# Two normalised attention layers: multi-scale linear, then block-sparse plus linear, with residuals

A Trainium2 kernel in raw Bass, and a series of changes to it. Each change is traced through the code, then its result is given.

Each engine runs its own program inside one `nc.Block()`, and each loops over the batches with `Fori(0, n_batch)`. The sync engine loads `X`, moves convolution pairs and value blocks, and stores `X` to `out`. The tensor engine fills PSUM banks 0 to 3 in numbered items, of which the scalar engine empties the even ones and the vector engine the odd ones, counted by `s_it` and `s_free`. The gpsimd engine clears buffers, builds operands and adds results to `X`. The two layers lay different buffers over the same `arena`, so semaphore thresholds that grow with the batch or the head order the reuse between engines.

## The inputs

The reference program's inputs, by name, type and shape:

~~~text
x: float32 [8, 256, 64, 64]
L0_conv_w_qkv: float32 [768, 256, 1, 1]
L0_conv_w_dw: float32 [768, 1, 5, 5]
L0_conv_w_pw: float32 [768, 8, 1, 1]
L0_conv_w_proj: float32 [256, 512, 1, 1]
L1_conv_qkv_w: float32 [768, 256]
L1_conv_out_w: float32 [256, 256]
L1_conv_proj_lw: float32 [64, 64]
L1_conv_proj_lb: float32 [64]
~~~

## The kernel

This version passes the check below. Parts that the changes do not touch are left out, as marked.

~~~python
from contextlib import ExitStack
import concourse.bass as bass
from concourse import mybir
F32 = mybir.dt.float32
I32 = mybir.dt.int32
U32 = mybir.dt.uint32
ALU = mybir.AluOpType
ACT = mybir.ActivationFunctionType
AX = mybir.AxisListType
P = 128
C, HH, WW = 256, 64, 64
L = HH * WW
KT = C // P
PL, R = 16, 16
PW = R + 1
PAD = PW * PW
CH = 512
NCH = L // CH
NH, D = 4, 64
NBLK = L // D
TOPK = 6
D1 = D + 1
KVW = D + 2 * D1
GN_EPS, ATT_EPS, LIN_EPS = 1e-5, 1e-15, 1e-6
I_QKV, I_CK, I_CV, I_SUM0, I_CQ, I_SUM1, I_ATT0, I_ATT1, I_PROJ, HALF_ITEMS = 0, 24, 32, 40, 58, 66, 82, 98, 114, 130
L0_ITEMS = 2 * HALF_ITEMS
D_ITEMS = KT * NCH
ITEMS = L0_ITEMS + 2 * D_ITEMS
IT = ITEMS // 2
SUM_ITEMS = (18, 16)
PAIRS = 48
PARTS = (1, 2, 0)
TAPS = 72
TP = 16
XADDS = 32
def conv_item(n):
    g, m = n // 24, n % 24
    return g * HALF_ITEMS + (I_CK, I_CV, I_CQ)[m // 8] + m % 8
def count(i, e):
    return (i - e) // 2 + 1
class Order:
    def __init__(self, eng, sem, base, total):
        self.eng, self.sem, self.base, self.total, self.n = eng, sem, base, total, 0
    def after(self, ins):
        self.n += 1
        ins.then_inc(self.sem, 1)
        self.eng.wait_ge(self.sem, self.base + self.n)
    def close(self):
        assert self.n == self.total, (self.n, self.total)
def build(nc, x, w0, taps, wp, w1, wo, lw, lb, consts, out, n_batch):
    with ExitStack() as ctx:
        def sb(name, shape, dt=F32):
            return ctx.enter_context(nc.sbuf_tensor(name, shape, dt))
        def sem(name):
            return ctx.enter_context(nc.semaphore(name))
        W0 = sb("W0", [P, KT, 3 * C])
        WP = sb("WP", [P, 4, C])
        W1 = sb("W1", [P, KT, NH, 3 * D])
        WO = sb("WO", [P, NH, C])
        CST = sb("CST", [P, 2 * P + 4])
        ident, same8 = CST[:, 0:P], CST[:, P:2 * P]
        HALVES = CST[:, 2 * P:2 * P + 2]
        QSC = CST[:, 2 * P + 3:2 * P + 4]
        EPSV = CST[:, 2 * P + 2:2 * P + 3]
        SMALL = 192
        SM = sb("SM", [P, SMALL])
        X = sb("X", [P, KT, L])
        XN = sb("XN", [P, KT, L])
        ARENA = 31098
        arena = sb("arena", [P, ARENA])
        PS = ctx.enter_context(nc.psum_tensor("PS", [P, 8, CH], F32))
        class Region:
            def __init__(self, tensor, size):
                self.t, self.size, self.at = tensor, size, 0
            def take(self, n):
                self.at += n
                assert self.at <= self.size, (self.at, self.size)
                return self.t[:, self.at - n:self.at]
        small = Region(SM, SMALL)
        STATS = small.take(KT * 8 * 6).rearrange("p (k c s) -> p k c s", k=KT, c=8)
        MV = small.take(2 * KT)
        GM = small.take(2 * KT)
        DEV = small.take(KT)
        SQ = small.take(KT)
        VAR = small.take(KT)
        STD = small.take(KT)
        RSTD = small.take(KT)
        NBIAS = small.take(KT)
        KSUM = small.take(2)
        BIAS = small.take(KT)
        LB = small.take(1)
        MX = small.take(8)
        SU = small.take(8)
        RC = small.take(8)
        NM = small.take(2)
        DNQ = small.take(4)
        RNQ = small.take(4)
        MX8 = small.take(8 * NH)
        l0 = Region(arena, ARENA)
        RAW = [l0.take(PL * PAD) for _ in range(3)]
        AGG = [RAW[1][:, 0:L], l0.take(L), l0.take(L)]
        IN = [l0.take(2 * PAD) for _ in range(3)]
        OUTG = [l0.take(2 * 256) for _ in range(3)]
        TW = [l0.take(2 * CH) for _ in range(2)]
        DW = [l0.take(8 * TAPS) for _ in range(2)]
        KTS = [l0.take(2 * P) for _ in range(2)]
        VTS = [l0.take(2 * (P + 1)) for _ in range(2)]
        WN, WD = [l0.take(P) for _ in range(2)], [l0.take(P) for _ in range(2)]
        DN = [l0.take(CH) for _ in range(2)]
        ADD0 = DN
        l1 = Region(arena, ARENA)
        KVB = l1.take(NBLK * KVW)
        kvb = KVB.rearrange("p (m n) -> p m n", m=NBLK)
        QS = l1.take(L)
        OT = l1.take(2 * L)
        VN = [l1.take(8 * D1) for _ in range(2)]
        QBD = [l1.take(4 * P) for _ in range(2)]
        PR = [l1.take(TOPK * D) for _ in range(2)]
        PT = [l1.take(TOPK * D) for _ in range(2)]
        SG = [l1.take(8 * D) for _ in range(2)]
        ON = [l1.take(4 * D) for _ in range(2)]
        KVT = l1.take(D1)
        ADD1 = SG
        XBM = PR[0][:, 0:KT * NBLK].rearrange("p (k n) -> p k n", k=KT)
        QB, KB, SC = PT[0][:, 0:4 * NBLK], PT[1][:, 0:4 * NBLK], PR[1][:, 0:4 * NBLK]
        IDX = sb("IDX", [D, 8 * NH], I32)
        IU = sb("IU", [D, 8 * NH], U32)
        IDXR = l1.take(2 * 8 * NBLK)[0:1, :].bitcast(I32)
        def chunk_of(tile, c):
            f = 2 * c
            oy, ox = f // 8, (f % 4) // 2
            return tile.rearrange("p (f r c) -> p f r c", f=PL, r=PW)[:, f:f + 2, oy:oy + R, ox:ox + R]
        def raw_half(j, h):
            start = h * P + (PL * PAD - 36 * P if h >= 18 else 0)
            return RAW[j][:, start:start + P]
        def agg_half(j, h):
            return AGG[j][:, h * P:(h + 1) * P]
        def planes(ap):
            return ap.rearrange("p (f r c) -> p f r c", f=2, r=R)
        def natural(tile, fy):
            return tile.rearrange("p (r fy c fx) -> p fy fx r c", fy=4, c=R, fx=4)[:, fy]
        def x_planes(kt, c):
            f = 2 * c
            return natural(X[:, kt, :], f // 4)[:, f % 4:f % 4 + 2]
# ... lines 145 to 199 left out
        block = ctx.enter_context(nc.Block())
        def wait_emptied(eng, b, i):
            for e in range(2):
                eng.wait_ge(s_free[e], b * IT + 2 + count(i, e))
        def wait_filled(eng, b, i):
            eng.wait_ge(s_it[i % 2], b * IT + count(i, i % 2))
        def settle(eng):
            eng.sem_inc(s_settled, 1)
        @block.sync
        def _(sp):
            for dst, src in ((W0[:], w0), (WP[:], wp), (W1[:], w1), (WO[0:D], wo), (CST[:], consts),
                             (arena[0:D, 0:P], lw), (LB[0:D, :], lb)):
                sp.dma_start(dst, src).then_inc(s_w, 16)
            with sp.Fori(0, n_batch) as b:
                sp.wait_ge(s_st, b * 32)
                for kt in range(KT):
                    sp.dma_start(X[:, kt, :], x[bass.ds(b, 1), kt].rearrange("o p n -> (o p) n")).then_inc(s_ld, 16)
                def load_taps(t):
                    if t >= 2:
                        sp.wait_ge(s_tw, b * PAIRS + 4 * (t - 1))
                    g, j, hf = t // 6, PARTS[t % 6 // 2], t % 2
                    sp.dma_start(DW[t % 2], taps[j * 2 + g, hf]).then_inc(s_taps[t % 2], 16)
                def load_pair(n):
                    g, j, pr = n // 24, PARTS[n % 24 // 8], n % 8
                    if n % 4 == 0 and 1 <= n // 4 <= 10:
                        load_taps(n // 4 + 1)
                    if n >= 3:
                        wait_filled(sp, b, conv_item(n - 3))
                    if pr == 0:
                        settle(sp)
                        wait_emptied(sp, b, g * HALF_ITEMS + I_QKV + 8 * j + 7)
                    for a in range(2):
                        ch = 8 * (2 * pr + a)
# ... lines 233 to 235 left out
                def store_pair(n):
                    j, pr = PARTS[n % 24 // 8], n % 8
                    i = conv_item(n)
                    sp.wait_ge(s_free[i % 2], b * IT + 2 + count(i, i % 2))
                    for a in range(2):
                        ch = 8 * (2 * pr + a)
                        sp.dma_start(AGG[j][ch:ch + 8, :].rearrange("p (f n) -> p f n", f=PL),
                                     OUTG[n % 3][:, a * 256:(a + 1) * 256]).then_inc(s_og[n % 3], 16)
                load_taps(0)
                load_taps(1)
                for g in range(2):
                    for k in range(24 + 2):
                        if k < 24:
                            load_pair(24 * g + k)
                        if k >= 2:
                            store_pair(24 * g + k - 2)
                sp.wait_ge(s_idx, b + 1)
                sp.wait_ge(s_zero1, b + 1)
                for hp in range(2):
                    if hp == 1:
                        sp.wait_ge(s_one, b * 64 + 32)
                    for hl in range(2):
                        h = 2 * hp + hl
                        sp.dma_start(IDXR[:, hl * 8 * NBLK:(hl + 1) * 8 * NBLK].rearrange("o (n k) -> o n k", k=8),
                                     IDX[:, 8 * h:8 * h + 8]).then_inc(s_ir[hl], 16)
                    with sp.Fori(0, 2) as hl:
                        hd = b * NH + 2 * hp + hl
                        for gr in range(4):
                            sp.wait_ge(s_raw, hd * TP + 4 * (gr + 1))
                            v = VN[gr % 2].rearrange("p (t n) -> p t n", t=8)[:, :, 0:D]
                            blocks = kvb.rearrange("p (t u) n -> p t u n", u=2)[:, 8 * gr:8 * gr + 8]
                            for u in range(2):
                                for half in range(2):
                                    col = D + D1 * half
                                    sp.dma_start(blocks[D * half:D * (half + 1), :, u, col:col + D],
                                                 v[D * u:D * (u + 1)]).then_inc(s_vd[gr % 2], 16)
                sp.wait_ge(s_xp, (b + 1) * XADDS)
                settle(sp)
                sp.wait_ge(s_free[1], b * IT + 2 + count(ITEMS - 1, 1))
                for kt in range(KT):
                    sp.dma_start(out[bass.ds(b, 1), kt].rearrange("o p n -> (o p) n"), X[:, kt, :]).then_inc(s_st, 16)
            sp.wait_ge(s_st, 32 * n_batch)
        @block.gpsimd
        def _(pool):
            pool.wait_ge(s_bias, 2)
            with pool.Fori(0, n_batch) as b:
                pool.wait_ge(s_it[1], b * IT)
                pool.wait_ge(s_xp, b * XADDS)
                settle(pool)
                for j in range(3):
                    pool.memset(RAW[j], 0.0).then_inc(s_zero, 1)
                for s in range(2):
                    pool.memset(VTS[s].rearrange("p (u n) -> p u n", u=2)[:, :, P:P + 1], 1.0).then_inc(s_zero, 1)
                def toeplitz(n):
                    t = n // 4
                    if n % 4 == 0:
                        pool.wait_ge(s_taps[t % 2], b * 96 + 16 * (t // 2 + 1))
# ... lines 293 to 303 left out
                def add_to_x(n, i, buf, target):
                    pool.wait_ge(s_free[0], b * IT + 2 + count(i, 0))
                    pool.tensor_tensor(target, target, buf, ALU.add).then_inc(s_xp, 1)
                for g in range(2):
                    for n in range(24 * g, 24 * g + 24):
# ... lines 309 to 331 left out
                for hp in range(2):
                    with pool.Fori(0, 2) as hl:
                        hd = b * NH + 2 * hp + hl
                        for p in range(TP):
                            sg = SG[p % 2].rearrange("p (u s d) -> p u s d", u=2, s=4)
                            feat = sg[:, :, 1:4:2, :]
                            rc = RC[:, 4 * (p % 2):4 * (p % 2) + 4].rearrange("p (u s) -> p u s", u=2)
                            pool.wait_ge(s_rc, hd * TP + p + 1)
                            pool.tensor_tensor(feat, feat, rc.unsqueeze(3).broadcast_to([P, 2, 2, D]),
                                               ALU.mult).then_inc(s_nrm, 1)
                        pool.wait_ge(s_tbe, (hd + 1) * TP)
                        settle(pool)
                        def spread_q(quad, s):
                            src = QS[:, bass.ds(quad * 4 * D, 4 * D)].rearrange("p (n c) -> p n c", n=4)
                            pool.tensor_tensor(QBD[s].rearrange("p (n h c) -> p n h c", n=4, h=2),
                                               src.unsqueeze(2).broadcast_to([P, 4, 2, D]),
                                               HALVES.unsqueeze(1).unsqueeze(3).broadcast_to([P, 4, 2, D]),
                                               ALU.mult).then_inc(s_qbd, 1)
                        spread_q(0, 0)
                        spread_q(1, 1)
                        with pool.Fori(1, 8) as qq:
                            for s in range(2):
                                pool.wait_ge(s_o, hd * 16 + 2 * qq + (s - 1))
                                settle(pool)
                                spread_q(2 * qq + s, s)
                    for k in range(8):
                        i = 2 * k
                        add_to_x(16 + 8 * hp + k, L0_ITEMS + D_ITEMS * hp + i, ADD1[k % 2],
                                 X[:, i // 8, (i % 8) * CH:(i % 8 + 1) * CH])
        @block.tensor
        def _(pe):
            pe.wait_ge(s_w, 16 * 7)
            for h in range(NH):
# ... lines 365 to 373 left out
            with pe.Fori(0, n_batch) as b:
                def bank(i):
                    return PS[:, i % 4, :]
                def claim(i):
                    pe.wait_ge(s_free[i % 2], b * IT + i // 2 + 1)
                def hand(i, ins):
                    ins.then_inc(s_it[i % 2], 1)
                def group_sums(layer):
                    for k in range(2):
                        pe.wait_ge(s_mv, b * 4 + 2 * layer + 1 + k)
                        nc.tensor.matmul(PS[:, 6, 8 * k:8 * k + (4, 2)[k]], lhsT=same8, rhs=(MV, SQ)[k],
                                         start=True, stop=True).then_inc(s_gm, 1)
# ... lines 386 to 388 left out
                for g in range(2):
# ... lines 390 to 405 left out
                    def kv_sums(src, half, i0):
                        n_items = SUM_ITEMS[src]
                        def add_up(t):
                            i = i0 + t
                            pe.wait_ge(s_free[i % 2], b * IT + 2 + count(i, i % 2))
                            for u in range(2):
                                last = nc.tensor.matmul(PS[:, 4 + src, 0:P + 1], lhsT=KTS[t % 2][:, u * P:(u + 1) * P],
                                                        rhs=VTS[t % 2][:, u * (P + 1):(u + 1) * (P + 1)],
                                                        start=(t == 0 and u == 0), stop=(t == n_items - 1 and u == 1))
                            if t == n_items - 1:
                                last.then_inc(s_kv, 1)
# ... lines 417 to 426 left out
                    def attend(src, i0):
                        pe.wait_ge(s_w2, b * 4 + 2 * g + src + 1)
                        for c in range(NCH):
                            q = chunk_of(RAW[0], c) if src == 0 else AGG[0][:, c * CH:(c + 1) * CH]
                            for i, w in ((i0 + 2 * c, WD[src]), (i0 + 2 * c + 1, WN[src])):
                                claim(i)
                                hand(i, nc.tensor.matmul(bank(i), lhsT=w, rhs=q, start=True, stop=True))
                    def wait_stored(n):
                        for k in range(3):
                            pe.wait_ge(s_og[k], b * 512 + 32 * ((n - k) // 3 + 1))
                    for j in range(3):
                        for c in range(NCH):
                            i = base + I_QKV + 8 * j + c
                            claim(i)
                            for kt in range(KT):
                                last = nc.tensor.matmul(bank(i), lhsT=W0[:, kt, (2 * j + g) * P:(2 * j + g + 1) * P],
                                                        rhs=XN[:, kt, c * CH:(c + 1) * CH],
                                                        start=(kt == 0), stop=(kt == KT - 1))
                            hand(i, last)
# ... lines 446 to 466 left out
                pe.wait_ge(s_xbm, b + 1)
                for h in range(NH):
                    for part in range(2):
                        for kt in range(KT):
                            last = nc.tensor.matmul(PS[0:D, 5 + part, h * NBLK:(h + 1) * NBLK],
                                                    lhsT=W1[:, kt, h, part * D:(part + 1) * D], rhs=XBM[:, kt, :],
                                                    start=(kt == 0), stop=(kt == KT - 1))
                last.then_inc(s_qkb, 1)
                pe.wait_ge(s_qkc, b + 1)
                settle(pe)
                for h in range(NH):
                    cols = slice(h * NBLK, (h + 1) * NBLK)
                    last = nc.tensor.matmul(PS[0:D, 7, cols], lhsT=QB[0:D, cols], rhs=KB[0:D, cols],
                                            start=True, stop=True)
                last.then_inc(s_sc, 1)
                pe.wait_ge(s_sc, b + 1)
                pe.wait_ge(s_zero1, b + 1)
                pe.wait_ge(s_idx, b + 1)
                for hp in range(2):
                    wait_emptied(pe, b, L0_ITEMS + D_ITEMS * hp - 1)
                    settle(pe)
                    with pe.Fori(0, 2) as hl:
                        hd = b * NH + 2 * hp + hl
                        def turn(p):
                            pe.wait_ge(s_nrm, hd * TP + p + 1)
                            if p >= 2:
                                pe.wait_ge(s_tbe, hd * TP + p - 1)
                            sg = SG[p % 2]
                            vn = VN[p // 4 % 2]
                            for u in range(2):
                                k_ck = sg[:, (4 * u + 2) * D:(4 * u + 4) * D]
                                nc.tensor.transpose(PS[:, 2 + p % 2, u * P:(u + 1) * P],
                                                    sg[:, 4 * u * D:(4 * u + 2) * D], ident)
                                nc.tensor.transpose(PS[:, 2 + p % 2, (2 + u) * P:(3 + u) * P], k_ck, ident)
                            for u in range(2):
                                t = 2 * (p % 4) + u
                                last = nc.tensor.matmul(PS[:, 7, 0:D1], lhsT=sg[:, (4 * u + 2) * D:(4 * u + 4) * D],
                                                        rhs=vn[:, t * D1:(t + 1) * D1],
                                                        start=(p == 0 and u == 0), stop=(p == TP - 1 and u == 1))
                            last.then_inc(s_tb, 1)
                        for p in range(TP):
                            if p >= 2:
                                pe.wait_ge(s_raw, hd * TP + p - 1)
                            for u in range(2):
                                t = 2 * p + u
                                for kt in range(KT):
                                    last = nc.tensor.matmul(
                                        PS[:, p % 2, u * 3 * D:(u + 1) * 3 * D], lhsT=XN[:, kt, t * P:(t + 1) * P],
                                        rhs=W1[:, kt, bass.ds(2 * hp + hl, 1), :].rearrange("p o n -> p (o n)"),
                                        start=(kt == 0), stop=(kt == KT - 1))
                            last.then_inc(s_qp, 1)
                            if p >= 1:
                                turn(p - 1)
                        turn(TP - 1)
                        pe.wait_ge(s_tbe, (hd + 1) * TP)
                        for k in range(2):
                            pe.wait_ge(s_vd[k], (hd + 1) * 128)
# ... lines 524 to 526 left out
                        def offsets(n):
                            regs = [pe.value_load(IDXR[:, bass.ds(hl * (8 * NBLK) + n * 8 + j, 1)], min_val=0,
                                                  max_val=(NBLK - 1) * KVW) for j in range(TOPK)]
                            return regs
                        def turn_probs(m, u8):
                            pe.wait_ge(s_p, hd * NBLK + m + 1)
                            pe.wait_ge(s_a, hd * NBLK + m + 1)
                            for j in range(3):
                                last = nc.tensor.transpose(PS[:, 2 + u8 % 2, j * P:(j + 1) * P],
                                                           PR[u8 % 2][:, j * P:(j + 1) * P], ident)
                            last.then_inc(s_t, 1)
                        def apply(m, u8):
                            off = offsets(m)
                            pe.wait_ge(s_pt, hd * NBLK + m + 1)
                            o = PS[:, 4 + u8 // 4, (u8 % 4) * D1:(u8 % 4 + 1) * D1]
                            nc.tensor.matmul(o, lhsT=QBD[u8 // 4][:, (u8 % 4) * P:(u8 % 4 + 1) * P], rhs=KVT,
                                             start=True, stop=False)
                            for j in range(TOPK):
                                last = nc.tensor.matmul(o, lhsT=PT[u8 % 2][:, (j // 2) * P:(j // 2 + 1) * P],
                                                        rhs=KVB[:, bass.ds(off[j] + (D + D1 * (j % 2)), D1)],
                                                        start=False, stop=(j == TOPK - 1))
                            if u8 % 4 == 3:
                                last.then_inc(s_o, 1)
                        def turn_out(quad, s):
                            pe.wait_ge(s_on, hd * 16 + quad + 1)
                            pe.wait_ge(s_one, hd * 16 + quad)
                            for k in range(2):
                                last = nc.tensor.transpose(PS[:, 6, (2 * s + k) * P:(2 * s + k + 1) * P],
                                                           ON[s][:, k * P:(k + 1) * P], ident)
                            last.then_inc(s_ont, 1)
                        def step(n, u8, first, quad):
                            if u8 % 4 == 0:
                                pe.wait_ge(s_qbd, hd * 16 + quad + 1)
                            off = offsets(n)
                            q = QBD[u8 // 4][:, (u8 % 4) * P:(u8 % 4 + 1) * P]
# ... lines 562 to 579 left out
                        turn_out(15, 1)
                        pe.wait_ge(s_one, hd * 16 + 16)
                    for ot in range(KT):
                        for c in range(NCH):
# ... lines 584 to 588 left out
                                                        start=(hh == 0), stop=(hh == 1))
                            hand(i, last)
        def empty_half(eng, e, b, g, copy, relu, between):
            base = g * HALF_ITEMS
            def conv(i0, n0, op):
                for pr in range(8):
                    i, n = i0 + pr, n0 + pr
                    if i % 2 == e:
                        wait_filled(eng, b, i)
                        eng.wait_ge(s_og[n % 3], b * 512 + 32 * (n // 3))
                        op(OUTG[n % 3], PS[:, i % 4, :]).then_inc(s_free[e], 1)
            def turned(i0, n_items):
                for t in range(n_items):
                    i = i0 + t
                    if i % 2 == e:
                        wait_filled(eng, b, i)
                        relu(KTS[t % 2], PS[:, i % 4, 0:2 * P])
                        copy(VTS[t % 2].rearrange("p (u n) -> p u n", u=2)[:, :, 0:P],
                             PS[:, i % 4, 2 * P:4 * P].rearrange("p (u n) -> p u n", u=2)).then_inc(s_free[e], 1)
            eng.wait_ge(s_zero, b * 6 + 5 + g)
            for j in range(3):
                for c in range(NCH):
                    i = base + I_QKV + 8 * j + c
                    if i % 2 == e:
                        wait_filled(eng, b, i)
                        copy(chunk_of(RAW[j], c), planes(PS[:, i % 4, :])).then_inc(s_free[e], 1)
            conv(base + I_CK, 24 * g, copy)
            conv(base + I_CV, 24 * g + 8, copy)
            turned(base + I_SUM0, SUM_ITEMS[0])
            between(0)
            conv(base + I_CQ, 24 * g + 16, relu)
            turned(base + I_SUM1, SUM_ITEMS[1])
            between(1)
        def x_chunk(layer, i):
            if layer == 0:
                return x_planes(i // NCH, i % NCH)
            return X[:, i // NCH, (i % NCH) * CH:(i % NCH + 1) * CH]
        def norm_chunk(layer, kt, q):
            if layer == 0:
                return (XN[:, kt, :].rearrange("p (fy fx r c) -> p fy fx r c", fy=4, fx=4, r=R)[:, q],
                        natural(X[:, kt, :], q))
            cols = slice(q * L // 4, (q + 1) * L // 4)
            return XN[:, kt, cols], X[:, kt, cols]
        @block.scalar
        def _(act):
            def copy(o, i):
                return nc.scalar.activation(o, i, ACT.Copy)
            def relu(o, i):
                return nc.scalar.activation(o, i, ACT.Relu)
            act.wait_ge(s_wo, 1)
            for h in range(NH):
                last = copy(WO[D:P, h, :], PS[D:P, h // 2, (h % 2) * C:(h % 2 + 1) * C])
            last.then_inc(s_bias, 1)
            act.sem_inc(s_free[0], 2)
            with act.Fori(0, n_batch) as b:
                def normalise(layer):
                    act.wait_ge(s_var, b * 2 + layer + 1)
                    nc.scalar.activation(STD, VAR, ACT.Sqrt).then_inc(s_std, 1)
                    act.wait_ge(s_rstd, b * 2 + layer + 1)
                    for q in range(4):
                        dst, src = norm_chunk(layer, 1, q)
                        nc.scalar.activation(dst, src, ACT.Identity, bias=NBIAS[:, 1:2],
                                             scale=RSTD[:, 1:2]).then_inc(s_xna, 1)
                def chunk_for_pool(n, i, buf, bias):
                    wait_filled(act, b, i)
                    if n % 8 >= 2:
                        act.wait_ge(s_xp, b * XADDS + n - 1)
                    nc.scalar.activation(buf, PS[:, i % 4, :], ACT.Identity, bias=bias).then_inc(s_free[0], 1)
                normalise(0)
                for g in range(2):
                    empty_half(act, 0, b, g, copy, relu, lambda src: None)
                    act.wait_ge(s_xp, b * XADDS + 8 * g)
                    for src, i0 in enumerate((I_ATT0, I_ATT1)):
                        for c in range(NCH):
                            i = g * HALF_ITEMS + i0 + 2 * c
                            wait_filled(act, b, i)
                            act.wait_ge(s_free[1], b * IT + 2 + count(i - 3, 1))
                            nc.scalar.activation(DN[c % 2], PS[:, i % 4, :], ACT.Copy,
                                                 bias=ATT_EPS).then_inc(s_free[0], 1)
                    act.wait_ge(s_free[1], b * IT + 2 + count(g * HALF_ITEMS + I_PROJ - 1, 1))
                    for k in range(8):
                        chunk_for_pool(8 * g + k, g * HALF_ITEMS + I_PROJ + 2 * k, ADD0[k % 2], 0.0)
                normalise(1)
                act.wait_ge(s_qkb, b + 1)
                copy(QB[0:D, :], PS[0:D, 5, 0:4 * NBLK])
                copy(KB[0:D, :], PS[0:D, 6, 0:4 * NBLK]).then_inc(s_qkc, 1)
                act.wait_ge(s_zero1, b + 1)
                for hp in range(2):
                    act.wait_ge(s_xp, b * XADDS + 16 + 8 * hp)
                    settle(act)
                    with act.Fori(0, 2) as hl:
                        hd = b * NH + 2 * hp + hl
                        def store_turned(p):
                            act.wait_ge(s_tb, hd * TP + p + 1)
                            copy(kvb[:, 4 * p:4 * p + 4, 0:D],
                                 PS[:, 2 + p % 2, 2 * P:4 * P].rearrange("p (m n) -> p m n", m=4))
                            nc.scalar.activation(QS[:, p * 2 * P:(p + 1) * 2 * P], PS[:, 2 + p % 2, 0:2 * P], ACT.Copy,
                                                 scale=QSC).then_inc(s_tbe, 1)
                        for p in range(TP):
                            act.wait_ge(s_qp, hd * TP + p + 1)
                            if p % 4 == 0:
                                act.wait_ge(s_vd[p // 4 % 2], hd * 128 + 64 * (p // 8))
                            sg = SG[p % 2].rearrange("p (u s d) -> p u s d", u=2, s=4)
                            ps = PS[:, p % 2, 0:6 * D].rearrange("p (u s d) -> p u s d", u=2, s=3)
                            vn = VN[p // 4 % 2].rearrange("p (t n) -> p t n", t=8)
                            copy(sg[:, :, 0:4:2, :], ps[:, :, 0:2, :])
                            copy(vn[:, 2 * (p % 4):2 * (p % 4) + 2, 0:D], ps[:, :, 2, :]).then_inc(s_raw, 1)
                            act.wait_ge(s_sub, hd * TP + p + 1)
                            feat = sg[:, :, 1:4:2, :]
                            nc.scalar.activation(feat, feat, ACT.Exp).then_inc(s_exp, 1)
                            if p >= 2:
                                store_turned(p - 2)
                        store_turned(TP - 2)
                        store_turned(TP - 1)
                        def exp(n, u8):
                            act.wait_ge(s_nm, hd * NBLK + n + 1)
                            nc.scalar.activation(PR[u8 % 2][0:D, :], PS[0:D, u8 % 2, 0:TOPK * D], ACT.Exp,
                                                 bias=NM[0:D, u8 % 2:u8 % 2 + 1]).then_inc(s_p, 1)
                        def store_probs(m, u8):
                            act.wait_ge(s_t, hd * NBLK + m + 1)
                            copy(PT[u8 % 2], PS[:, 2 + u8 % 2, 0:TOPK * D]).then_inc(s_pt, 1)
                        exp(0, 0)
                        for u8 in range(1, 8):
# ... lines 712 to 722 left out
        def _(dve):
            def copy(o, i):
                return nc.vector.tensor_copy(o, i)
            def relu(o, i):
                return nc.vector.tensor_scalar(o, i, 0.0, None, ALU.max)
# ... lines 728 to 730 left out
            DVE_N = 2 * 6 + 4 + 4 * NCH + 3
            with dve.Fori(0, n_batch) as b:
                order = Order(dve, s_dve, b * DVE_N, DVE_N)
                def normalise(layer):
                    for kt in range(KT):
                        for c in range(8):
                            last = nc.vector.bn_stats(STATS[:, kt, c, :], X[:, kt, c * CH:(c + 1) * CH])
                    order.after(last)
                    settle(dve)
                    mv = MV.rearrange("p (k s) -> p k s", k=KT)
                    gm = GM.rearrange("p (k s) -> p k s", k=KT)
                    nc.vector.bn_aggr(mv[:, 0, :], STATS[:, 0])
                    nc.vector.bn_aggr(mv[:, 1, :], STATS[:, 1]).then_inc(s_mv, 1)
                    dve.wait_ge(s_gm, b * 4 + 2 * layer + 1)
                    order.after(nc.vector.tensor_scalar(GM, PS[:, 6, 0:2 * KT], 1.0 / 8, None, ALU.mult))
                    order.after(nc.vector.tensor_tensor(DEV, mv[:, :, 0], gm[:, :, 0], ALU.subtract))
                    nc.vector.tensor_tensor(SQ, DEV, DEV, ALU.mult).then_inc(s_mv, 1)
                    dve.wait_ge(s_gm, b * 4 + 2 * layer + 2)
                    order.after(nc.vector.scalar_tensor_tensor(out=VAR, in0=PS[:, 6, 8:8 + KT], scalar=1.0 / 8,
                                                               in1=gm[:, :, 1], op0=ALU.mult, op1=ALU.add))
                    nc.vector.tensor_scalar(VAR, VAR, GN_EPS, None, ALU.add).then_inc(s_var, 1)
                    dve.wait_ge(s_std, b * 2 + layer + 1)
                    order.after(nc.vector.reciprocal(RSTD, STD))
                    order.after(nc.vector.tensor_tensor(NBIAS, gm[:, :, 0], RSTD, ALU.mult))
                    nc.vector.tensor_scalar(NBIAS, NBIAS, -1.0, None, ALU.mult).then_inc(s_rstd, 1)
                    for q in range(4):
                        dst, src = norm_chunk(layer, 0, q)
                        nc.vector.tensor_scalar(dst, src, GM[:, 0:1], RSTD[:, 0:1], ALU.subtract,
                                                ALU.mult).then_inc(s_xnd, 1)
                dve.wait_ge(s_ld, (b + 1) * 32)
                normalise(0)
                for g in range(2):
                    def kv_weights(src):
                        dve.wait_ge(s_kv, b * 4 + 2 * g + src + 1)
                        order.after(nc.vector.tensor_copy(KSUM[:, src:src + 1], PS[:, 4 + src, P:P + 1]))
                        nc.vector.tensor_tensor(WN[src], PS[:, 4 + src, 0:P], same8, ALU.mult)
                        nc.vector.tensor_scalar(WD[src], same8, KSUM[:, src:src + 1], None,
                                                ALU.mult).then_inc(s_w2, 1)
                    empty_half(dve, 1, b, g, copy, relu, kv_weights)
                    for src, i0 in enumerate((I_ATT0, I_ATT1)):
                        for c in range(NCH):
                            i = g * HALF_ITEMS + i0 + 2 * c + 1
                            dve.wait_ge(s_free[0], b * IT + 2 + count(i - 1, 0))
                            order.after(nc.vector.reciprocal(DN[c % 2], DN[c % 2]))
                            wait_filled(dve, b, i)
# ... lines 776 to 781 left out
                    for k in range(8):
# ... lines 783 to 786 left out
                        ins.then_inc(s_free[1], 1)
                dve.wait_ge(s_xp, b * XADDS + 16)
                dve.wait_ge(s_free[1], b * IT + 2 + count(L0_ITEMS - 1, 1))
                normalise(1)
                dve.wait_ge(s_xna, b * 8 + 8)
# ... lines 792 to 808 left out
                for hp in range(2):
                    with dve.Fori(0, 2) as hl:
                        hd = b * NH + 2 * hp + hl
                        torder = Order(dve, s_dveb, hd * 2 * TP, 2 * TP)
                        def sums(p):
                            dve.wait_ge(s_exp, hd * TP + p + 1)
                            feat = SG[p % 2].rearrange("p (u s d) -> p u s d", u=2, s=4)[:, :, 1:4:2, :]
                            part = slice(4 * (p % 2), 4 * (p % 2) + 4)
                            torder.after(nc.vector.tensor_reduce(SU[:, part].rearrange("p (u s) -> p u s", u=2), feat,
                                                                 AX.X, ALU.add))
                            nc.vector.reciprocal(RC[:, part], SU[:, part]).then_inc(s_rc, 1)
                        for p in range(TP):
                            dve.wait_ge(s_raw, hd * TP + p + 1)
                            sg = SG[p % 2].rearrange("p (u s d) -> p u s d", u=2, s=4)
                            qk, feat = sg[:, :, 0:4:2, :], sg[:, :, 1:4:2, :]
                            mx = MX[:, 4 * (p % 2):4 * (p % 2) + 4].rearrange("p (u s) -> p u s", u=2)
                            torder.after(nc.vector.tensor_reduce(mx, qk, AX.X, ALU.max))
                            nc.vector.tensor_tensor(feat, qk, mx.unsqueeze(3).broadcast_to([P, 2, 2, D]),
                                                    ALU.subtract).then_inc(s_sub, 1)
                            if p >= 1:
                                sums(p - 1)
                        sums(TP - 1)
                        torder.close()
                        dve.wait_ge(s_tb, (hd + 1) * TP)
                        nc.vector.tensor_scalar(KVT[D:P, :], PS[D:P, 7, 0:D1], -1.0, None,
                                                ALU.mult).then_inc(s_kvt, 1)
                        def maxima(n, u8):
                            dve.wait_ge(s_s, hd * NBLK + n + 1)
                            nc.vector.tensor_reduce(NM[0:D, u8 % 2:u8 % 2 + 1], PS[0:D, u8 % 2, 0:TOPK * D], AX.X,
                                                    ALU.max, negate=True).then_inc(s_nm, 1)
                            copy(PR[u8 % 2][D:P, :], PS[D:P, u8 % 2, 0:TOPK * D]).then_inc(s_a, 1)
                        def normalise_out(quad, s):
                            o = PS[:, 4 + s, 0:4 * D1].rearrange("p (n c) -> p n c", n=4)
                            chain = hd * 32 + 2 * quad
                            dve.wait_ge(s_o, hd * 16 + quad + 1)
                            nc.vector.tensor_scalar(DNQ.unsqueeze(2), o[:, :, D:D1], EPSV, None,
                                                    ALU.add).then_inc(s_dvec, 1)
# ... lines 846 to 855 left out
                            last.then_inc(s_on, 1)
                        def store_out(quad, s):
                            dve.wait_ge(s_ont, hd * 16 + quad + 1)
                            copy(OT[:, bass.ds(hl * L + quad * 4 * D, 4 * D)],
                                 PS[:, 6, 2 * s * P:(2 * s + 2) * P]).then_inc(s_one, 1)
                        def step(n, u8, first, quad):
                            maxima(n, u8)
                            if u8 % 4 == 1 and not (first and u8 <= 5):
                                store_out(quad - 2, u8 // 4)
                            if u8 % 4 == 2 and not (first and u8 == 2):
                                normalise_out(quad - 1, (u8 // 4 + 1) % 2)
# ... lines 867 to 886 left out
def kernel(**inputs):
# ... lines 888 to 919 left out
    for name, v in a.items():
        v = np.ascontiguousarray(v)
        arrays[f"in_{name}"] = v
        args.append(nc.dram_tensor(f"in_{name}", v.shape, mybir.dt.from_np(v.dtype), kind="ExternalInput").ap())
    out = nc.dram_tensor("out", (n_batch, KT, P, L), F32, kind="ExternalOutput").ap()
# ... lines 925 to 928 left out
~~~

## The check

Each version is built for the chip and then run in the instruction-level simulator with its race detector on. The run must end, and the outputs must be finite and agree with the reference within bounds. A version can fail by a data race (a PSUM bank conflict among them), a semaphore race, a deadlock, NaN or inf, wrong values, a read of memory that it has not written, or a refusal by the build. The simulator fills memory that was never written with NaN and refuses most reads of bytes that still belong to an earlier tile.

## Change 1, to the kernel above

~~~diff
--- before.py
+++ after.py
@@ -210,8 +210,11 @@
             for dst, src in ((W0[:], w0), (WP[:], wp), (W1[:], w1), (WO[0:D], wo), (CST[:], consts),
                              (arena[0:D, 0:P], lw), (LB[0:D, :], lb)):
                 sp.dma_start(dst, src).then_inc(s_w, 16)
+            sp.sem_inc(s_st, 16)
+            for s in s_og:
+                sp.sem_inc(s, 32)
             with sp.Fori(0, n_batch) as b:
-                sp.wait_ge(s_st, b * 32)
+                sp.wait_ge(s_st, b * 32 + 16)
                 for kt in range(KT):
                     sp.dma_start(X[:, kt, :], x[bass.ds(b, 1), kt].rearrange("o p n -> (o p) n")).then_inc(s_ld, 16)
                 def load_taps(t):
~~~

The change adds 16 to `s_st` and 32 to each semaphore in `s_og` before the batch loop, and raises the loop-head wait on `s_st` by 16. Two things are to be checked: whether the last wait on `s_st` is met only after every store to `out` has landed, and whether the `s_og` waits in `conv` and `wait_stored` are met only after the `OUTG` stores they stand for.

`s_st` now starts at 16 and gains 32 per batch, so it ends at 32 * n_batch + 16. The last wait still reads `sp.wait_ge(s_st, 32 * n_batch)`, so one of the final two stores may be in flight when it passes. That is a fault, but it lies behind the whole loop.

Inside batch 0, `store_pair(n)` adds 2 × 16 to `s_og[n % 3]`, on top of the new 32. `conv` keeps `b * 512 + 32 * (n // 3)`. Pair 3 asks for 32, which the initial increment alone supplies. Pair 6 is item 24 + 6 = 30, even, hence the scalar engine's, and asks `s_og[0]` for 64.

Pair 0's stores bring the count to 64, pair 3's to 96. The Trainium skill's page "DMA: Bandwidth & Descriptors" states that increments of two DMAs in flight on one semaphore fill in for each other. The wait can pass on pair 0's increments or on a mixture. `wait_stored` is short by the same 32.

Verdict: it fails with a semaphore race.

Result: the version failed with a semaphore race.

~~~text
SemaphoreRace: Activation (I-11738) waits for semaphore $123 conv_out0 >= 64, which can be met by SP (I-101) (incremented it to 48), SP (I-102) (incremented it to 64) and also by SP (I-131) (incremented it to 80), SP (I-132) (incremented it to 96): on hardware the wait may pass after either.
~~~

## Change 2, to the kernel above

~~~diff
--- before.py
+++ after.py
@@ -210,8 +210,11 @@
             for dst, src in ((W0[:], w0), (WP[:], wp), (W1[:], w1), (WO[0:D], wo), (CST[:], consts),
                              (arena[0:D, 0:P], lw), (LB[0:D, :], lb)):
                 sp.dma_start(dst, src).then_inc(s_w, 16)
+            sp.sem_inc(s_st, 16)
+            for s in s_og:
+                sp.sem_inc(s, 32)
             with sp.Fori(0, n_batch) as b:
-                sp.wait_ge(s_st, b * 32)
+                sp.wait_ge(s_st, b * 32 + 16)
                 for kt in range(KT):
                     sp.dma_start(X[:, kt, :], x[bass.ds(b, 1), kt].rearrange("o p n -> (o p) n")).then_inc(s_ld, 16)
                 def load_taps(t):
@@ -274,13 +277,12 @@
                 sp.wait_ge(s_free[1], b * IT + 2 + count(ITEMS - 1, 1))
                 for kt in range(KT):
                     sp.dma_start(out[bass.ds(b, 1), kt].rearrange("o p n -> (o p) n"), X[:, kt, :]).then_inc(s_st, 16)
-            sp.wait_ge(s_st, 32 * n_batch)
+            sp.wait_ge(s_st, 32 * n_batch + 16)
         @block.gpsimd
         def _(pool):
             pool.wait_ge(s_bias, 2)
             with pool.Fori(0, n_batch) as b:
-                pool.wait_ge(s_it[1], b * IT)
-                pool.wait_ge(s_xp, b * XADDS)
+                pool.wait_ge(s_ld, (b + 1) * 32)
                 settle(pool)
                 for j in range(3):
                     pool.memset(RAW[j], 0.0).then_inc(s_zero, 1)
@@ -433,7 +435,7 @@
                                 hand(i, nc.tensor.matmul(bank(i), lhsT=w, rhs=q, start=True, stop=True))
                     def wait_stored(n):
                         for k in range(3):
-                            pe.wait_ge(s_og[k], b * 512 + 32 * ((n - k) // 3 + 1))
+                            pe.wait_ge(s_og[k], b * 512 + 32 * ((n - k) // 3 + 2))
                     for j in range(3):
                         for c in range(NCH):
                             i = base + I_QKV + 8 * j + c
@@ -549,7 +551,8 @@
                                 last.then_inc(s_o, 1)
                         def turn_out(quad, s):
                             pe.wait_ge(s_on, hd * 16 + quad + 1)
-                            pe.wait_ge(s_one, hd * 16 + quad)
+                            if not isinstance(quad, int) or quad > 0:
+                                pe.wait_ge(s_one, hd * 16 + quad)
                             for k in range(2):
                                 last = nc.tensor.transpose(PS[:, 6, (2 * s + k) * P:(2 * s + k + 1) * P],
                                                            ON[s][:, k * P:(k + 1) * P], ident)
@@ -595,7 +598,7 @@
                     i, n = i0 + pr, n0 + pr
                     if i % 2 == e:
                         wait_filled(eng, b, i)
-                        eng.wait_ge(s_og[n % 3], b * 512 + 32 * (n // 3))
+                        eng.wait_ge(s_og[n % 3], b * 512 + 32 * (n // 3 + 1))
                         op(OUTG[n % 3], PS[:, i % 4, :]).then_inc(s_free[e], 1)
             def turned(i0, n_items):
                 for t in range(n_items):
@@ -657,7 +660,8 @@
                 normalise(0)
                 for g in range(2):
                     empty_half(act, 0, b, g, copy, relu, lambda src: None)
-                    act.wait_ge(s_xp, b * XADDS + 8 * g)
+                    if g:
+                        act.wait_ge(s_xp, b * XADDS + 8)
                     for src, i0 in enumerate((I_ATT0, I_ATT1)):
                         for c in range(NCH):
                             i = g * HALF_ITEMS + i0 + 2 * c
~~~

The change starts `s_st` and `s_og` at offsets, shifts their waits, starts each gpsimd batch on `s_ld`, and omits some first-pass waits on `s_one` and `s_xp`. Two things are to be checked: whether every wait on `s_og` and `s_st` carries its semaphore's offset, and whether `s_ld` at `(b + 1) * 32` implies that the previous batch's accesses to the bytes of `RAW` and `VTS` are finished.

`store_pair` adds 32 to `s_og[n % 3]`, which starts at 32; 48 pairs over three buffers make 512 per batch. `conv` asks for `32 * (n // 3 + 1)` above `b * 512`: the initial 32 plus 32 for each of that buffer's n // 3 earlier pairs. `wait_stored` asks for the initial 32 plus the stores through pair n. `s_st` starts at 16, and both its waits carry `+ 16`.

`RAW` lies over `KVB` and part of `QS`, `VTS` over `SG[1]` and `ON[0]`. The loads raising `s_ld` follow the wait on `s_st`, hence the previous batch's stores, hence its 32 adds on `s_xp` and the emptying of item 291. Matmuls complete in program order (the Trainium skill, "TensorE: Matmul & The Clock Gate"), so the reads of `KVB` and `ON` ahead of item 291 are over. The tensor engine had awaited `s_vd`, `s_tbe`, `s_qbd` and `s_on`; the adds end the reads of `SG`.

For quad 0, the dropped threshold was awaited as `hd * 16 + 16` in the head before, and is 0 for the first head. For g = 0, `s_var` follows `dve.wait_ge(s_ld, (b + 1) * 32)`, which implies the omitted count.

Verdict: it passes the check.

Result: the version passed the check.

## Change 3, to the kernel above

~~~diff
--- before.py
+++ after.py
@@ -352,7 +352,6 @@
                         with pool.Fori(1, 8) as qq:
                             for s in range(2):
                                 pool.wait_ge(s_o, hd * 16 + 2 * qq + (s - 1))
-                                settle(pool)
                                 spread_q(2 * qq + s, s)
                     for k in range(8):
                         i = 2 * k
@@ -473,7 +472,6 @@
                                                     start=(kt == 0), stop=(kt == KT - 1))
                 last.then_inc(s_qkb, 1)
                 pe.wait_ge(s_qkc, b + 1)
-                settle(pe)
                 for h in range(NH):
                     cols = slice(h * NBLK, (h + 1) * NBLK)
                     last = nc.tensor.matmul(PS[0:D, 7, cols], lhsT=QB[0:D, cols], rhs=KB[0:D, cols],
@@ -484,7 +482,6 @@
                 pe.wait_ge(s_idx, b + 1)
                 for hp in range(2):
                     wait_emptied(pe, b, L0_ITEMS + D_ITEMS * hp - 1)
-                    settle(pe)
                     with pe.Fori(0, 2) as hl:
                         hd = b * NH + 2 * hp + hl
                         def turn(p):
@@ -506,6 +503,7 @@
                             last.then_inc(s_tb, 1)
                         for p in range(TP):
                             if p >= 2:
+                                pe.wait_ge(s_sub, hd * TP + p - 1)
                                 pe.wait_ge(s_raw, hd * TP + p - 1)
                             for u in range(2):
                                 t = 2 * p + u
@@ -549,7 +547,6 @@
                                 last.then_inc(s_o, 1)
                         def turn_out(quad, s):
                             pe.wait_ge(s_on, hd * 16 + quad + 1)
-                            pe.wait_ge(s_one, hd * 16 + quad)
                             for k in range(2):
                                 last = nc.tensor.transpose(PS[:, 6, (2 * s + k) * P:(2 * s + k + 1) * P],
                                                            ON[s][:, k * P:(k + 1) * P], ident)
~~~

The change removes three `settle` calls and the `s_one` wait in `turn_out`, and adds a tensor-engine wait on `s_sub` before the projection matmuls. Two things are to be checked: whether the waits ahead of the removed `settle` calls still order the instructions that follow them, and whether `s_on` in `turn_out` implies that the earlier `store_out` reads of PSUM bank 6 are finished.

`settle` consists of `eng.sem_inc(s_settled, 1)`, which adds and does not wait. The wait on `s_o` still stands ahead of `spread_q`, `pe.wait_ge(s_qkc, b + 1)` ahead of the score matmuls, and `wait_emptied` ahead of the head loop, each on the engine it holds. Those orders remain.

`turn_out(quad, s)` writes half s of bank 6, last read by `store_out(quad - 2, s)`. For quads 0 and 1 that reader belongs to the head before, which the tensor engine ended by awaiting `s_one` at `hd * 16 + 16`. In the vector engine's `step`, `store_out(quad - 2, u8 // 4)` comes at u8 % 4 == 1, `normalise_out` of quad - 1 at u8 % 4 == 2. The read of quad q - 1 thus precedes the `s_on` increment of quad q; quad 15's half was read by `store_out` of quad 13 in the steps of quad 15. The vector queue is strict FIFO (the Trainium skill, "PSUM — Partial Sum Buffer"), so `s_on` covers those reads.

The new `s_sub` wait concerns p - 2. `turn(p - 2)`, one trip earlier, awaited `s_nrm`, which follows `s_exp` and `s_sub`, so it adds no circle.

Verdict: it passes the check.

Result: the version passed the check.

## Change 4, on top of change 2

~~~diff
--- before.py
+++ after.py
@@ -690,7 +690,7 @@
                                                  scale=QSC).then_inc(s_tbe, 1)
                         for p in range(TP):
                             act.wait_ge(s_qp, hd * TP + p + 1)
-                            if p % 4 == 0:
+                            if p % 4 == 0 and p >= 8:
                                 act.wait_ge(s_vd[p // 4 % 2], hd * 128 + 64 * (p // 8))
                             sg = SG[p % 2].rearrange("p (u s d) -> p u s d", u=2, s=4)
                             ps = PS[:, p % 2, 0:6 * D].rearrange("p (u s d) -> p u s d", u=2, s=3)
~~~

The change makes the scalar engine wait on `s_vd` only at `p` equal to 8 and 12, no longer at 0 and 4. Two things are to be checked: whether the previous head's DMA reads of both `VN` buffers are finished, by some other chain of waits, before `p` 0 and 4 write them, and whether the kept waits cover the current head's reads of `VN`.

The sync engine's four DMAs per group raise `s_vd[gr % 2]` by 64, so each of the two semaphores gains 128 per head. After a head's turns the tensor engine runs `pe.wait_ge(s_vd[k], (hd + 1) * 128)` for both k. Only behind that wait does it reach the next head's projection matmuls, which raise `s_qp`. `act.wait_ge(s_qp, hd * TP + p + 1)` still runs at every p. The writes to `VN[0]` at p = 0 and `VN[1]` at p = 4 therefore follow all 16 DMAs of the head before. For head 0 the dropped threshold was 0.

In the current head, group 0 reads `VN[0]` as filled at p 0 to 3, and group 1 reads `VN[1]` as filled at p 4 to 7. At p = 8 `VN[0]` is written again, behind `s_vd[0]` at hd * 128 + 64, which is group 0's four DMAs; p = 12 asks the same of `s_vd[1]` for group 1. Group 2 starts at `s_raw` hd * TP + 12 and group 3 at hd * TP + 16, both raised after the matching wait, so their increments cannot stand in.

Verdict: it passes the check.

Result: the version passed the check.

## Change 5, on top of change 4

~~~diff
--- before.py
+++ after.py
@@ -277,7 +277,7 @@
                 sp.wait_ge(s_free[1], b * IT + 2 + count(ITEMS - 1, 1))
                 for kt in range(KT):
                     sp.dma_start(out[bass.ds(b, 1), kt].rearrange("o p n -> (o p) n"), X[:, kt, :]).then_inc(s_st, 16)
-            sp.wait_ge(s_st, 32 * n_batch + 16)
+            sp.wait_ge(s_st, 32 * n_batch)
         @block.gpsimd
         def _(pool):
             pool.wait_ge(s_bias, 2)
~~~

The change lowers the threshold of the last wait on `s_st` from `32 * n_batch + 16` to `32 * n_batch`, and keeps the initial increment of 16. Two things are to be checked: whether the loop-head wait at `b * 32 + 16` is met only after the earlier batches' stores have read `X`, and whether the last wait is met only after both final stores to `out` have landed.

`sp.sem_inc(s_st, 16)` starts the count at 16, and the two stores of a batch add 16 each. At the head of batch b all earlier stores together make b * 32 + 16, which is the threshold there. Batch b's own stores are issued behind that wait, so only the complete set of earlier stores can meet it. The loads then overwrite `X` after it has been read.

On the last trip the head wait leaves `s_st` at 16 + 32 * (n_batch - 1), which is 32 * n_batch - 16. The stores for kt = 0 and kt = 1 are issued with no wait between them, and together they bring the count to 32 * n_batch + 16. The last wait asks only for `32 * n_batch`, which is 16 short of that total.

The 16 of the kt = 0 store meets it, and so does the 16 of the kt = 1 store. The same threshold can be reached by either increment, with the other still outstanding. The sync engine then passes its last wait on `s_st` while half of the last batch's `out` may not have landed.

Verdict: it fails with a semaphore race.

Result: the version failed with a semaphore race.

~~~text
SemaphoreRace: SP (I-15168) waits for semaphore $104 x_stored >= 256, which can be met by SP (I-608) (incremented it to 256) and also by SP (I-609) (incremented it to 272): on hardware the wait may pass after either.
~~~
